# Pacing of the deferred scatters (kept token chunks and padding zeros) into the expert token table during the shared-expert steps

A Trainium2 kernel in raw Bass, reviewed for correctness before it was run.

## The reference

~~~python
import numpy as np
import jax
import jax.numpy as jnp
def _softmax(x, axis=-1):
    return jax.nn.softmax(x, axis=axis)
def _gelu(x):
    return jax.nn.gelu(x, approximate=True)
def _silu(x):
    return jax.nn.silu(x)
def _sigmoid(x):
    return jax.nn.sigmoid(x)
def _layernorm(x, axis=-1, eps=1e-05):
    m = jnp.mean(x, axis=axis, keepdims=True)
    v = jnp.var(x, axis=axis, keepdims=True)
    return (x - m) / jnp.sqrt(v + eps)
def _scatter_add(tgt, idx, src, axis=0):
    return tgt.at[idx].add(src)
def _segment_sum(src, seg, n):
    return jax.ops.segment_sum(src, seg, n)
kernel_name = 'mk_prb_d1_jaxref_r4_2e98cc'
def setup_inputs(seed: int=0):
    np.random.seed(seed)
    _w = jnp.asarray
    def _L0_attn_setup():
        import jax, jax.numpy as jnp
        import numpy as np
        import math
        DIM_EMB = 256
        KSQRT = math.sqrt(DIM_EMB)
        key = jax.random.key(seed)
        ks = jax.random.split(key, 7)
        b, t, e, d = (4, 1024, DIM_EMB, 256)
        s = 1.0 / math.sqrt(e)
        return {'x': jax.random.normal(ks[0], (b, t, e), dtype=jnp.float32), 'Wq': jax.random.normal(ks[1], (d, e), dtype=jnp.float32) * s, 'bq': jax.random.normal(ks[2], (d,), dtype=jnp.float32) * s, 'Wk': jax.random.normal(ks[3], (d, e), dtype=jnp.float32) * s, 'bk': jax.random.normal(ks[4], (d,), dtype=jnp.float32) * s, 'Wv': jax.random.normal(ks[5], (d, e), dtype=jnp.float32) * s, 'bv': jax.random.normal(ks[6], (d,), dtype=jnp.float32) * s}
    _L0_attn_in = _L0_attn_setup()
    def _L0_ffn_setup():
        import jax, jax.numpy as jnp
        import numpy as np
        DIM = 256
        MOE_HID = 128
        SHARED_HID = 512
        N_EXPERTS = 16
        TOP_K = 2
        NORM_TOPK_PROB = True
        key = jax.random.key(seed)
        ks = jax.random.split(key, 9)
        s = 0.02
        x = jax.random.normal(ks[0], (2, 256, DIM), dtype=jnp.float32)
        Wg = jax.random.normal(ks[1], (N_EXPERTS, DIM), dtype=jnp.float32) * s
        We_gate = jax.random.normal(ks[2], (N_EXPERTS, MOE_HID, DIM), dtype=jnp.float32) * s
        We_up = jax.random.normal(ks[3], (N_EXPERTS, MOE_HID, DIM), dtype=jnp.float32) * s
        We_down = jax.random.normal(ks[4], (N_EXPERTS, DIM, MOE_HID), dtype=jnp.float32) * s
        Ws_gate = jax.random.normal(ks[5], (SHARED_HID, DIM), dtype=jnp.float32) * s
        Ws_up = jax.random.normal(ks[6], (SHARED_HID, DIM), dtype=jnp.float32) * s
        Ws_down = jax.random.normal(ks[7], (DIM, SHARED_HID), dtype=jnp.float32) * s
        Wsg = jax.random.normal(ks[8], (1, DIM), dtype=jnp.float32) * s
        return {'x': x, 'Wg': Wg, 'We_gate': We_gate, 'We_up': We_up, 'We_down': We_down, 'Ws_gate': Ws_gate, 'Ws_up': Ws_up, 'Ws_down': Ws_down, 'Wsg': Wsg}
    _L0_ffn_in = _L0_ffn_setup()
    _d = {'L0_attn_x': _L0_attn_in['x'], 'L0_attn_Wq': _L0_attn_in['Wq'], 'L0_attn_bq': _L0_attn_in['bq'], 'L0_attn_Wk': _L0_attn_in['Wk'], 'L0_attn_bk': _L0_attn_in['bk'], 'L0_attn_Wv': _L0_attn_in['Wv'], 'L0_attn_bv': _L0_attn_in['bv'], 'L0_ffn_Wg': _L0_ffn_in['Wg'], 'L0_ffn_We_gate': _L0_ffn_in['We_gate'], 'L0_ffn_We_up': _L0_ffn_in['We_up'], 'L0_ffn_We_down': _L0_ffn_in['We_down'], 'L0_ffn_Ws_gate': _L0_ffn_in['Ws_gate'], 'L0_ffn_Ws_up': _L0_ffn_in['Ws_up'], 'L0_ffn_Ws_down': _L0_ffn_in['Ws_down'], 'L0_ffn_Wsg': _L0_ffn_in['Wsg']}
    _x0 = _d['L0_attn_x']
    _d['L0_attn_x'] = jax.random.normal(jax.random.fold_in(jax.random.key(seed), 1), (4, 1024, 256), dtype=_x0.dtype)
    del _x0
    return _d
def reference(L0_attn_x, L0_attn_Wq, L0_attn_bq, L0_attn_Wk, L0_attn_bk, L0_attn_Wv, L0_attn_bv, L0_ffn_Wg, L0_ffn_We_gate, L0_ffn_We_up, L0_ffn_We_down, L0_ffn_Ws_gate, L0_ffn_Ws_up, L0_ffn_Ws_down, L0_ffn_Wsg):
    def _L0_attn_ref(x, Wq, bq, Wk, bk, Wv, bv):
        import jax, jax.numpy as jnp
        import numpy as np
        import math
        DIM_EMB = 256
        KSQRT = math.sqrt(DIM_EMB)
        q = jnp.einsum('bte,de->btd', x, Wq) + bq
        k = jnp.einsum('bte,de->btd', x, Wk) + bk
        v = jnp.einsum('bte,de->btd', x, Wv) + bv
        dot = jnp.einsum('bqd,bkd->bqk', q, k) / KSQRT
        p = jax.nn.softmax(dot, axis=-1)
        z = jnp.einsum('bqk,bkd->bqd', p, v)
        return z
    def _L0_ffn_ref(x, Wg, We_gate, We_up, We_down, Ws_gate, Ws_up, Ws_down, Wsg):
        import jax, jax.numpy as jnp
        import numpy as np
        DIM = 256
        MOE_HID = 128
        SHARED_HID = 512
        N_EXPERTS = 16
        TOP_K = 2
        NORM_TOPK_PROB = True
        B, S, D = x.shape
        xt = x.reshape(-1, D)
        gates = jax.nn.softmax(xt @ Wg.T, axis=-1)
        scores, inds = jax.lax.top_k(gates, TOP_K)
        if NORM_TOPK_PROB:
            scores = scores / jnp.sum(scores, axis=-1, keepdims=True)
        g = jnp.einsum('td,ehd->teh', xt, We_gate)
        u = jnp.einsum('td,ehd->teh', xt, We_up)
        h = jax.nn.silu(g) * u
        y_all = jnp.einsum('teh,edh->ted', h, We_down)
        y_sel = jnp.take_along_axis(y_all, inds[:, :, None], axis=1)
        y = jnp.sum(y_sel * scores[:, :, None], axis=1)
        shared = jax.nn.silu(xt @ Ws_gate.T) * (xt @ Ws_up.T) @ Ws_down.T
        y = y + jax.nn.sigmoid(xt @ Wsg.T) * shared
        return y.reshape(B, S, D)
    x = L0_attn_x
    xn = _layernorm(x, axis=-1)
    x = x + _L0_attn_ref(xn, L0_attn_Wq, L0_attn_bq, L0_attn_Wk, L0_attn_bk, L0_attn_Wv, L0_attn_bv) + _L0_ffn_ref(xn, L0_ffn_Wg, L0_ffn_We_gate, L0_ffn_We_up, L0_ffn_We_down, L0_ffn_Ws_gate, L0_ffn_Ws_up, L0_ffn_Ws_down, L0_ffn_Wsg)
    return x
_drawn_inputs = setup_inputs
def setup_inputs(seed=0):
    import zlib
    import numpy as np
    out = dict(_drawn_inputs(seed))
    spreads = {}
    factors = {'L0_attn_bq': 47.474,
     'L0_attn_bk': 64.0,
     'L0_ffn_Wg': 7.174,
     'L0_ffn_We_gate': 6.738,
     'L0_ffn_We_up': 6.659,
     'L0_ffn_We_down': 6.641,
     'L0_ffn_Ws_gate': 4.715,
     'L0_ffn_Ws_up': 4.671,
     'L0_ffn_Ws_down': 4.686,
     'L0_ffn_Wsg': 8.0,
     'L0_attn_Wq': 3.081,
     'L0_attn_Wk': 2.711,
     'L0_attn_bv': 3.711}
    for name, (base, spread) in spreads.items():
        noise = np.random.default_rng([zlib.crc32(name.encode()), seed]).standard_normal(out[name].shape)
        drawn = base * np.exp(spread * noise) if base else spread * noise
        out[name] = jnp.asarray(drawn.astype(out[name].dtype))
    for name, factor in factors.items():
        out[name] = (out[name] * factor).astype(out[name].dtype)
    return out
~~~

## The kernel before

This version passed the check below.

Parts that the change does not touch are left out, as marked.

~~~python
from contextlib import ExitStack
import numpy as np
import concourse.bass as bass
from concourse import mybir
F32 = mybir.dt.float32
F32R = mybir.dt.float32r
BF16 = mybir.dt.bfloat16
I32 = mybir.dt.int32
U32 = mybir.dt.uint32
ALU = mybir.AluOpType
ACT = mybir.ActivationFunctionType
X = mybir.AxisListType.X
P = 128
NB, NT, D = 4, 1024, 256
TILES = NB * NT // P
BT = NT // P
KD = D // P
NE, HID = 16, 128
SH = 512
SJ = SH // P
TOPK = 2
CT = 4
CHUNK = CT * P
NCH = TILES // CT
BLOCKS = TOPK * TILES + NE
PAIRS = BLOCKS // 2
RC = NE + 2
EPS = 1e-5
XR = 4
KEEP = 4
XF = 4
BANK = 512
HI, LO = 0, 1
PASSES = ((HI, HI), (HI, LO), (LO, HI))
def shape_constants():
# ... lines 36 to 46 left out
    f = np.concatenate([
        np.eye(P, dtype=np.float32),
        np.tile(np.arange(NE, dtype=np.float32), (P, 1)),
        np.tile((np.arange(NE)[None, :] <= np.arange(NE)[:, None]).reshape(-1).astype(np.float32), (P, 1)),
        np.tile(np.arange(BLOCKS, dtype=np.float32), (P, 1)),
# ... lines 52 to 78 left out
def build(nc, x, Wq, bq, Wk, bk, Wv, bv, Wg, We_gate, We_up, We_down, Ws_gate, Ws_up, Ws_down, Wsg,
          const_f, const_b, out):
    ctx = ExitStack()
    with ctx:
# ... lines 83 to 94 left out
        EWC = 3 * D
# ... lines 96 to 150 left out
        CB = P + 2 + NE
# ... lines 152 to 184 left out
        ps = ctx.enter_context(nc.psum_tensor("ps", [P, 8, BANK], F32))
        xtab = nc.dram_tensor("xtab", ((BLOCKS + NE) * P, D), F32, kind="Internal").ap()
        ytab = nc.dram_tensor("ytab", (BLOCKS * P, D), F32, kind="Internal").ap()
        def sig(name):
            return Signal(ctx.enter_context(nc.semaphore(name)))
# ... lines 190 to 247 left out
        def product(dst, stationary, moving, waits, signal=None, steps=KD):
            n, total, ev = 0, steps * len(PASSES), None
            for k in range(steps):
                for a, b in PASSES:
# ... lines 252 to 258 left out
        def turn(dst, srcs, waits, signal):
            ev = None
            for n, s in enumerate(srcs):
                last = n == len(srcs) - 1
                ev = pe(waits if n == 0 else [],
                        lambda e, n=n, s=s: e.transpose(dst[:, n * P:(n + 1) * P], s, ident),
# ... lines 265 to 272 left out
        def turn_and_split(srcs, hi, lo, waits, scale=None, out_waits=()):
            b = turn_bank()
            n = len(srcs) * P
            ready = turn(ps[:, b, :], srcs, [*waits, t_free[b]], p_t)
            t_free[b] = split(ps[:, b, 0:n], hi, lo, [ready], scale=scale, out_waits=out_waits)
# ... lines 278 to 320 left out
        QT = TILES // 4
# ... lines 322 to 368 left out
                w = 2
                srcs = [stage_s[:, 2, r * SH + k * P:r * SH + (k + 1) * P]
                        for k in (2 * (n - 2 * KD), 2 * (n - 2 * KD) + 1) for r in range(KD)]
            cols = slice(n * BANK, (n + 1) * BANK)
            return turn_and_split(srcs, sw[:, HI, cols], sw[:, LO, cols], [(s_ss[w], 16)])
        ew_loaded, ew_ready = [None] * NE, [None] * NE
        def expert_load(x_):
            r = x_ % 2
            load(sp, stage_e[:, r, 0:D], We_gate[x_], s_se[r], [stage_free[r]])
            load(sp, stage_e[:, r, D:2 * D], We_up[x_], s_se[r])
            ew_loaded[x_] = load(sp, stage_e[:, r, 2 * D:3 * D].rearrange("p (r h) -> p r h", h=HID),
                                 We_down[x_].rearrange("(r p) h -> p r h", p=P), s_se[r])
        def expert_turn(x_, out_waits=()):
            r = x_ % 2
            srcs = [stage_e[:, r, n * D + k * P:n * D + (k + 1) * P] for k in range(KD) for n in range(2)]
            turn_and_split(srcs, ew[:, x_, HI, 0:2 * D], ew[:, x_, LO, 0:2 * D], [ew_loaded[x_]], out_waits=out_waits)
            srcs = [stage_e[:, r, 2 * D + n * P:2 * D + (n + 1) * P] for n in range(2)]
            ew_ready[x_] = turn_and_split(srcs, ew[:, x_, HI, 2 * D:], ew[:, x_, LO, 2 * D:], [], out_waits=out_waits)
            stage_free[r] = (p_t, p_t.count)
            if x_ + 2 < NE:
                expert_load(x_ + 2)
        d_small = sig("routing_step")
        p_small = sig("routing_product")
        def small(waits, fn):
            last = (d_small, d_small.count) if d_small.count else None
            return dve([*waits, last], fn, d_small)
        per = P // NE
        def chosen(top):
            for k in range(TOPK):
                b = small([top], lambda e, k=k: e.tensor_copy(ek[:, k, :], idx8[:, :, k]))
            g = small([], lambda e: e.tensor_tensor(gap[:, :], top8[:, :, 0], top8[:, :, 1], ALU.subtract))
            for k in range(TOPK):
                c = small([b, const_in], lambda e, k=k: e.tensor_tensor(
                    hot[:, k, :, :], iota_e.unsqueeze(1).to_broadcast([P, TILES, NE]),
                    ek[:, k, :].unsqueeze(2).to_broadcast([P, TILES, NE]), ALU.is_equal))
            both = small([c], lambda e: e.tensor_tensor(hot[:, 2, :, :], hot[:, 0, :, :], hot[:, 1, :, :], ALU.add))
            th = act([g], lambda e: e.activation(score[:, 0, :], gap[:, :], ACT.Tanh, scale=0.5), a_th)
            second = dve([th], lambda e: e.tensor_scalar(
                score[:, 1, :], score[:, 0, :], -0.5, 0.5, ALU.mult, ALU.add), d_sc)
            dve([second], lambda e: e.tensor_scalar(
                score[:, 0, :], score[:, 0, :], 0.5, 0.5, ALU.mult, ALU.add), d_sc)
            return both
        def counts(both):
            for n in range(TILES // per):
                t = pe([both, cb_in], lambda e, n=n: e.matmul(
                    ps[:, 7, n:n + 1], hot[:, 2, n * per:(n + 1) * per, :], ones, start=True, stop=True),
                    p_small if n == TILES // per - 1 else None)
            return small([t], lambda e: e.tensor_copy(
                tot_b[:, :, :], ps[:, 7, 0:TILES // per].unsqueeze(2).to_broadcast([P, TILES // per, P])))
        def ranks(tb):
            pe([down_free[0]], lambda e: e.matmul(ps[:, 6, :], earlier, hot[:, 2, :, :], start=True, stop=False))
            for n in range(TILES // per):
                r = pe([tb], lambda e, n=n: e.matmul(ps[:, 6, :], tot_b[:, n, :], cb_before[:, n, :],
                                                     start=False, stop=(n == TILES // per - 1)))
            for n in range(TILES // per):
                r = pe([tb], lambda e, n=n: e.matmul(ps[:, 7, 16:16 + NE], tot_b[:, n, :], same_e,
                                                     start=(n == 0), stop=(n == TILES // per - 1)),
                       p_small if n == TILES // per - 1 else None)
            return r
        def slots(r):
            a = small([r], lambda e: e.tensor_scalar(nblk_i[:, 0, :], ps[:, 7, 16:16 + NE], float(P - 1), None, ALU.add))
            a = small([a], lambda e: e.tensor_scalar(nblk_i[:, 1, :], nblk_i[:, 0, :], 7, None, ALU.logical_shift_right))
            nb = small([a], lambda e: e.tensor_copy(nblk[:, 0, :], nblk_i[:, 1, :]))
            tt = slot_tmp[:, 0:NE, :]
            a = small([nb], lambda e: e.tensor_tensor(
                tt, tri_e.rearrange("p (a b) -> p a b", b=NE),
                nblk[:, 0, :].unsqueeze(1).to_broadcast([P, NE, NE]), ALU.mult))
            a = small([a], lambda e: e.tensor_reduce(nblk[:, 1, :], tt, X, ALU.add))
            a = small([a], lambda e: e.tensor_tensor(nblk[:, 2, :], nblk[:, 1, :], nblk[:, 0, :], ALU.subtract))
            s = small([a], lambda e: e.scalar_tensor_tensor(
                out=slot_tmp[:, :, :], in0=nblk[:, 2, :].unsqueeze(1).to_broadcast([P, TILES, NE]), scalar=float(P),
                in1=ps[:, 6, :].rearrange("p (t n) -> p t n", n=NE), op0=ALU.mult, op1=ALU.add))
            blk2 = blk_tmp[:, 0:TILES, :]
            for k in range(TOPK):
                m = small([s], lambda e, k=k: e.tensor_tensor(blk2, slot_tmp[:, :, :], hot[:, k, :, :], ALU.mult))
                m = small([m], lambda e, k=k: e.tensor_reduce(slotf[:, k, :], blk2, X, ALU.add))
            slots_ready = small([m], lambda e: e.tensor_copy(slot[:, :, :], slotf[:, :, :]))
            return slots_ready
        def slots_without_tokens():
            t = small([], lambda e: e.scalar_tensor_tensor(
                out=pad_tmp[:, 0, :], in0=nblk[:, 0, :], scalar=-float(P), in1=ps[:, 7, 16:16 + NE],
                op0=ALU.mult, op1=ALU.add))
            t = small([], lambda e: e.tensor_scalar(pad_tmp[:, 0, :], pad_tmp[:, 0, :], p_minus_p, None, ALU.is_le))
            t = small([], lambda e: e.tensor_scalar(
                pad_tmp[:, 1, :], nblk[:, 1, :], float(P), p_minus_p, ALU.mult, ALU.add))
            t = small([], lambda e: e.tensor_tensor(pad_tmp[:, 1, :], pad_tmp[:, 1, :], nowhere, ALU.subtract))
            t = small([], lambda e: e.tensor_tensor(pad_tmp[:, 0, :], pad_tmp[:, 0, :], pad_tmp[:, 1, :], ALU.mult))
            pad_ready = small([], lambda e: e.tensor_tensor(pad[:, :], pad_tmp[:, 0, :], nowhere, ALU.add))
            return pad_ready
        def experts_of_blocks():
            m = small([], lambda e: e.tensor_tensor(
                blk_tmp[:, :, :], nblk[:, 1, :].unsqueeze(1).to_broadcast([P, BLOCKS, NE]),
                iota_b.unsqueeze(2).to_broadcast([P, BLOCKS, NE]), ALU.is_le))
            m = small([m], lambda e: e.tensor_reduce(blk_f[:, :], blk_tmp[:, :, :], X, ALU.add))
            blk_ready = small([m], lambda e: e.tensor_scalar(blk_e[:, :], blk_f[:, :], float(NE - 1), None, ALU.min))
            return blk_ready
        xT_ready = [None] * NCH
        xT_free = [None, None]
        s_sc = [[sig(f"scattered{n}") for n in range(CT)], [sig(f"scattered_kept{n}") for n in range(CT)]]
        chunk_normed = {}
        s_pad = sig("zeros_scattered")
        def tokens_normed(c):
            for n in range(CT):
                i = CT * c + n
                normed = norm(xn[:, n, :], acc[:, i, :], i, xn_free[n], d_xn)
            chunk_normed[c] = [normed]
        def chunk_tile(c, n):
            return xn_keep[:, CT * c + n, :] if c < KEEP else xn[:, n, :]
        def tokens_in(c):
            if c < KEEP:
                chunk_normed[c] = [ev for g in range(CT // 2 * c, CT // 2 * (c + 1)) for ev in pair_normed[g]]
            for k in range(KD):
                xT_ready[c] = turn_and_split(
                    [chunk_tile(c, n)[:, k * P:(k + 1) * P] for n in range(CT)],
                    xT[:, c % 2, HI, k, :], xT[:, c % 2, LO, k, :], chunk_normed[c],
                    out_waits=[xT_free[c % 2]])
            if c >= KEEP:
                for n in range(CT):
                    xn_free[n] = [(p_t, p_t.count)]
        def scatter(c):
            for n in range(CT):
                i = CT * c + n
                for k in range(TOPK):
                    ev = pool([slots_ready, table_zeroed, *chunk_normed[c]],
                              lambda e, i=i, n=n, k=k: e.indirect_dma_start(
                        out=xtab, out_offset=bass.IndirectOffsetOnAxis(ap=slot[:, k, i:i + 1], axis=0),
                        in_=chunk_tile(c, n), in_offset=None, bounds_check=BLOCKS * P - 1, oob_is_err=True),
                        s_sc[c < KEEP][n], 16)
                if c >= KEEP:
                    xn_free[n].append(ev)
        def scatter_zeros(x_):
            pool([pad_ready], lambda e: e.indirect_dma_start(
                out=xtab, out_offset=bass.IndirectOffsetOnAxis(ap=pad[:, x_:x_ + 1], axis=0),
                in_=zero[:, :], in_offset=None, bounds_check=(BLOCKS + NE) * P - 1, oob_is_err=True), s_pad, 16)
        p_g, p_u, a_sil, d_h, p_d, d_sh = (sig(n) for n in (
            "gate", "up", "silu", "hidden", "shared_down", "shared_added"))
        a_hh, d_hl = sig("hidden_hi"), sig("hidden_lo")
        h_free = [None, None]
        h_ready = [None] * SJ
        turns = [0]
        def gate_up(c, j):
            r = turns[0] % 2
            turns[0] += 1
            bg, bu = 2 + 2 * r, 3 + 2 * r
            gcol = lambda b, k: sw[:, b, k * SH + j * P:k * SH + (j + 1) * P]
            ucol = lambda b, k: sw[:, b, (KD + k) * SH + j * P:(KD + k) * SH + (j + 1) * P]
            mov = lambda b, k: xT[:, c % 2, b, k, :]
            gate = product(ps[:, bg, :], gcol, mov, [xT_ready[c], sw_up, gu_free[r]], p_g)
            up = product(ps[:, bu, :], ucol, mov, [], p_u)
            if j == SJ - 1:
                xT_free[c % 2] = up
            s = act([gate, h_free[r]], lambda e: e.activation(sil[:, r, :], ps[:, bg, :], ACT.Silu), a_sil)
            h = dve([s, up], lambda e: e.tensor_tensor(sil[:, r, :], sil[:, r, :], ps[:, bu, :], ALU.mult), d_h)
            gu_free[r] = h
            return j, r, h
        def hidden(j, r, h):
            hi = act([h, hT_free[0]], lambda e: e.activation(hT[:, HI, j, :], sil[:, r, :], ACT.Copy), a_hh)
            h_ready[j] = dve([hi], lambda e: e.tensor_tensor(
                hT[:, LO, j, :], sil[:, r, :], hT[:, HI, j, :].bitcast(F32), ALU.subtract), d_hl)
            h_free[r] = h_ready[j]
        def down(c, m):
            b = 6 + (m if slots_done else 0)
            for n in (2 * m, 2 * m + 1):
                st = lambda a, j, n=n: hT[:, a, j, n * P:(n + 1) * P]
                mo = lambda a, j: sw[:, a, 2 * KD * SH + j * D:2 * KD * SH + (j + 1) * D]
                done = product(ps[:, b, (n % 2) * D:(n % 2 + 1) * D], st, mo,
                               [h_ready[SJ - 1], sw_all, down_free[b - 6]] if n % 2 == 0 else [], p_d, steps=SJ)
            for n in (2 * m, 2 * m + 1):
                i = CT * c + n
                down_free[b - 6] = dve(
                    [done, gate_scored[i // QT], xT_ready[c]], lambda e, i=i, n=n, b=b: e.scalar_tensor_tensor(
                        out=acc[:, i, :], in0=ps[:, b, (n % 2) * D:(n % 2 + 1) * D],
                        scalar=score[:, 2, i:i + 1], in1=acc[:, i, :], op0=ALU.mult, op1=ALU.add), d_sh)
            hT_free[0] = done
        held, late, slots_done, kept_scattered = [], list(range(NE)), [], []
        def hidden_held():
            while held:
                hidden(*held.pop(0))
        def expert_next():
            if late and slots_done:
                x_ = late.pop(0)
                expert_turn(x_, [] if x_ < 8 else kept_scattered if x_ < 12 else [blk_ready, (d_sc, d_sc.count)])
        def step_up(c, j):
            held.append(gate_up(c, j))
            if j == 0 and KEEP <= c + 1 < NCH:
                tokens_normed(c + 1)
            if j >= 2 or (c, j) == (0, 1):
                hidden_held()
            if (c, j) == (0, 1):
                tokens_in(1)
            if c >= KEEP:
                expert_next()
        def step_down(c, m):
            down(c - 1, m)
            if m == 1:
                hidden_held()
                if c + 1 < NCH:
                    tokens_in(c + 1)
                    if slots_done:
                        scatter(c + 1)
                        for _ in range(min(2, len(to_scatter))):
                            to_scatter.pop(0)()
                        kept_scattered[:] = [(s, s.count) for s in s_sc[1]]
        steps = []
        for c in range(NCH):
            steps += [lambda c=c, j=j: step_up(c, j) for j in (0, 1)]
            if c > 0:
                steps += [lambda c=c, m=m: step_down(c, m) for m in range(2)]
            steps += [lambda c=c, j=j: step_up(c, j) for j in range(2, SJ)]
        gu_free = [None, None]
        stats(0)
        root(0)
        inverse_std(0)
        pair_norm(0)
        pair_norm(1)
        stats(1)
        root(1)
        inverse_std(1)
        for g in range(TILES // 2 + 1):
            if g < TILES // 2:
                if g < 6:
                    pair_norm(g + 2)
                pair_turn(g)
            if g == 0:
                router_ready = turn_router()
                down_free = [router_ready, None]
                stage_free = [router_ready] * 2
                expert_load(0)
                expert_load(1)
                table_zeroed = zero_rest()
                stats(2)
                root(2)
            elif g == 1:
                stats(3)
                root(3)
                inverse_std(2)
                inverse_std(3)
            elif 3 <= g <= 6:
                stats(g + 1)
                if g == 6:
                    root(4, 5, 6, 7)
                    inverse_std(4, 5, 6, 7)
            if 0 < g < 4:
                shared_weights(2 * g - 2)
                sw_all = shared_weights(2 * g - 1)
            if g == 2:
                sw_up = sw_all
                tokens_in(0)
            if g == 3:
                hT_free = [sw_all]
            if g > 0:
                done = logits(g - 1)
                if 2 * g % QT == 0:
                    top = best_experts(2 * g // QT - 1, done)
            if g == TILES // 2:
                both = chosen(top)
            if 5 < g < TILES // 2 - 2:
                pair_norm(g + 2)
            if g > 2:
                steps.pop(0)()
        counted = counts(both)
        steps.pop(0)()
        ranked = ranks(counted)
        slots_ready = slots(ranked)
        pad_ready = slots_without_tokens()
        to_scatter = [lambda c=c: scatter(c) for c in range(KEEP)]
        to_scatter += [lambda c=c: [scatter_zeros(x_) for x_ in range(c * NE // 2, (c + 1) * NE // 2)] for c in range(2)]
        to_scatter.pop(0)()
        down_free = [slots_ready, pad_ready]
        slots_done.append(True)
        steps.pop(0)()
        blk_ready = experts_of_blocks()
        while steps:
            steps.pop(0)()
        all_scattered = [(s, s.count) for s in (*s_sc[0], *s_sc[1], s_pad)]
        s_xg = [sig(f"block_loaded{n}") for n in range(XR)]
        s_yg = [sig(f"block_stored{n}") for n in range(XR)]
        p_bt, p_bg, p_bh, p_by = (sig(n) for n in ("blk_turned", "blk_gate_up", "blk_h_turned", "blk_down"))
        a_bs, d_bh = sig("blk_silu"), sig("blk_hidden")
        q_by = [sig("blk_copied_v"), sig("blk_copied_a")]
        bt_free = list(t_free)
        xg_free = [(p_t, p_t.count)] * XR
        xgT_ready, h_done, hgT_ready = [None] * PAIRS, [None] * PAIRS, [None] * PAIRS
        xgT_free = [(p_u, p_u.count)] * 2
        ew_all = ew_ready[NE - 1]
        expert_of = {}
        def blk_load(b):
            q = b % XR
            return load(sp, xg[:, q, :, :], xtab[b * 2 * P:(b + 1) * 2 * P, :].rearrange("(n p) d -> p n d", p=P),
                        s_xg[q], [*all_scattered, xg_free[q]])
        def blk_turn(b, loaded):
            r, q = b % 2, b % XR
            t = turn(ps[:, r, :], [xg[:, q, n, k * P:(k + 1) * P] for n in range(2) for k in range(KD)],
                     [loaded, bt_free[r]], p_bt)
            xg_free[q] = t
            bt_free[r] = split(ps[:, r, :], xgT[:, r, HI, :], xgT[:, r, LO, :], [t], out_waits=[xgT_free[r]])
            xgT_ready[b] = bt_free[r]
        def read_experts(e, b):
            _, values = nc.values_load_multi_w_load_instructions(
                blk_e[0:1, 2 * b:2 * b + 4], engines=[mybir.EngineType.PE], min_val=0, max_val=NE - 1,
                skip_runtime_bounds_check_because="the chip clamps each block's expert to the last one")
            for n, value in enumerate(values):
                expert_of[2 * b + n] = value
        def weights(b, n, part, c0, width):
            return ew[:, bass.ds(expert_of[2 * b + n], 1), part, c0:c0 + width].rearrange("p a c -> p (a c)")
        def blk_gate_up(b):
            r = b % 2
            if b % 2 == 0:
                pe([blk_ready], lambda e: read_experts(e, b))
            for n in range(2):
                for q, (k, (a, w)) in enumerate([(k, pw) for k in range(KD) for pw in PASSES]):
                    last = q == KD * len(PASSES) - 1
                    done = pe([xgT_ready[b], ew_all, bg_free[r]], lambda e, n=n, k=k, a=a, w=w, q=q, last=last: e.matmul(
                        ps[:, 2 + r, n * D:(n + 1) * D], xgT[:, r, a, (n * KD + k) * P:(n * KD + k + 1) * P],
                        weights(b, n, w, k * 2 * HID, 2 * HID), start=(q == 0), stop=last), p_bg if last else None)
            xgT_free[r] = done
            gu = ps[:, 2 + r, :].rearrange("p (n c) -> p n c", n=2)
            s = act([done, silg_free[r]], lambda e: e.activation(silg[:, r, :, :], gu[:, :, 0:HID], ACT.Silu), a_bs)
            h = dve([s, hg_free[r]], lambda e: e.tensor_tensor(
                hg[:, r, :, :], silg[:, r, :, :], gu[:, :, HID:2 * HID], ALU.mult), d_bh)
            silg_free[r] = bg_free[r] = h_done[b] = h
        def blk_hidden(b):
            r = b % 2
            t = turn(ps[:, 4 + r, :], [hg[:, r, n, :] for n in range(2)], [h_done[b], bh_free[r]], p_bh)
            hg_free[r] = t
            bh_free[r] = split(ps[:, 4 + r, 0:2 * P], hgT[:, r, HI, :], hgT[:, r, LO, :], [t], out_waits=[hgT_free[r]])
            hgT_ready[b] = bh_free[r]
        def blk_down(b):
            r, y = b % 2, b % XR
            for n in range(2):
                for q, (a, w) in enumerate(PASSES):
                    last = q == len(PASSES) - 1
                    done = pe([hgT_ready[b], by_free[r]], lambda e, n=n, a=a, w=w, q=q, last=last: e.matmul(
                        ps[:, 6 + r, n * D:(n + 1) * D], hgT[:, r, a, n * P:(n + 1) * P],
                        weights(b, n, w, 2 * D, D), start=(q == 0), stop=last), p_by if last else None)
            hgT_free[r] = done
            src = ps[:, 6 + r, :].rearrange("p (n c) -> p n c", n=2)
            if b % 2:
                by_free[r] = act([done, yg_free[y]], lambda e: e.activation(yg[:, y, :, :], src, ACT.Copy), q_by[1])
            else:
                by_free[r] = dve([done, yg_free[y]], lambda e: e.tensor_copy(yg[:, y, :, :], src), q_by[0])
            yg_free[y] = load(sp, ytab[b * 2 * P:(b + 1) * 2 * P, :].rearrange("(n p) d -> p n d", p=P),
                              yg[:, y, :, :], s_yg[y], [by_free[r]])
        SCALE = float(D) ** -0.5
        s_wq = [sig(f"qkv_w_loaded{n}") for n in range(3)]
        s_xr = sig("x_reloaded")
        d_xr, p_xr = sig("x_renormed"), sig("batch_turned")
        bq_ready = dve([bias_in], lambda e: e.tensor_scalar(bqs[:, :], bqk[:, 0, :], SCALE, None, ALU.mult),
                       sig("bq_scaled"))
        w_ready = [None] * 3
        xr_free = []
        batch = {"vf_free": []}
        def attention_weights(n):
            b, ld = n % 2, wqkv_in[n]
            t = turn(ps[:, b, :], [stage_qkv[n][:, r, k * P:(k + 1) * P] for k in range(KD) for r in range(KD)],
                     [ld, bt_free[b]], p_bt)
            w_ready[n] = bt_free[b] = split(
                ps[:, b, :], wqkv[:, HI, n, :, :].rearrange("p k d -> p (k d)"),
                wqkv[:, LO, n, :, :].rearrange("p k d -> p (k d)"), [t], scale=SCALE if n == 0 else None)
            if n == 1:
                xr_free.append(t)
        def batch_load(b, u):
            i = b * BT + u * CT
            batch["loaded"] = load(sp, xr[:, :, :], x_t[:, i:i + CT, :], s_xr, xr_free)
        def batch_norm(b, u):
            for n in range(CT):
                batch["normed"] = norm(xr[:, n, :], xr[:, n, :], b * BT + u * CT + n, [batch["loaded"]], d_xr)
        def batch_tokens(b, u, banks, free):
            normed = batch["normed"]
            cols = slice(u * CHUNK, (u + 1) * CHUNK)
            evs = []
            for k in range(KD):
                t = turn(ps[:, banks[k], :], [xr[:, n, k * P:(k + 1) * P] for n in range(CT)],
                         [normed, *free[k]], p_xr)
                evs.append(split(ps[:, banks[k], :], xbT[HI][:, k, cols], xbT[LO][:, k, cols], [t],
                                 out_waits=batch["xbT_free"]))
            xr_free[:] = [t]
            batch["xbT_ready"] = evs[-1]
            return evs
        def first_tokens(u):
            bt_free[:] = batch_tokens(0, u, (0, 1), [[bt_free[0]], [bt_free[1]]])
        prepare = {4: lambda: attention_weights(0), 6: lambda: attention_weights(1), 8: lambda: attention_weights(2),
                   12: lambda: batch_load(0, 0), 18: lambda: batch_norm(0, 0), 20: lambda: first_tokens(0),
                   22: lambda: batch_load(0, 1), 28: lambda: batch_norm(0, 1), 30: lambda: first_tokens(1)}
        loaded = {b: blk_load(b) for b in range(XR)}
        blk_turn(0, loaded[0])
        down(NCH - 1, 0)
        down(NCH - 1, 1)
        shared_done = (d_sh, d_sh.count)
        bg_free, bh_free, by_free = list(gu_free), list(gu_free), list(down_free)
        yg_free = [(p_d, p_d.count)] * XR
        hgT_free = [(p_d, p_d.count)] * 2
        silg_free = [(p_d, p_d.count)] * 2
        hg_free = [(p_d, p_d.count)] * 2
        batch["xbT_free"] = [(p_d, p_d.count)]
        wqkv_in = [load(sp, stage_qkv[n][:, :, :], w.rearrange("(r p) c -> p r c", p=P), s_wq[n], [(p_d, p_d.count)])
                   for n, w in enumerate((Wq, Wk, Wv))]
        blk_turn(1, loaded[1])
        for b in range(PAIRS + 2):
            if b < PAIRS:
                blk_gate_up(b)
            if b > 1:
# ... lines 771 to 935 left out
_INS = ["L0_attn_x", "L0_attn_Wq", "L0_attn_bq", "L0_attn_Wk", "L0_attn_bk", "L0_attn_Wv", "L0_attn_bv",
        "L0_ffn_Wg", "L0_ffn_We_gate", "L0_ffn_We_up", "L0_ffn_We_down", "L0_ffn_Ws_gate", "L0_ffn_Ws_up",
        "L0_ffn_Ws_down", "L0_ffn_Wsg"]
def kernel(**inputs):
# ... lines 940 to 948 left out
    for name, a in given:
        arrays[f"in_{name}"] = a
        args.append(nc.dram_tensor(f"in_{name}", a.shape, mybir.dt.from_np(a.dtype), kind="ExternalInput").ap())
    args.append(nc.dram_tensor("out_0", (NB * NT, D), F32, kind="ExternalOutput").ap())
# ... lines 953 to 956 left out
~~~

## The change

Once routing slots are known, the tokens of the four kept chunks and the zero rows that pad each expert's last block are still to be scattered into `xtab`. These jobs wait in `to_scatter` and are interleaved with the shared-expert pipeline. The change issues one deferred job after each later chunk's own scatter instead of up to two. This spreads the Pool queue's descriptor work more evenly and delays the current chunk's scatter less.

~~~diff
--- before.py
+++ after.py
@@ -565,10 +565,9 @@
                 if c + 1 < NCH:
                     tokens_in(c + 1)
                     if slots_done:
                         scatter(c + 1)
-                        for _ in range(min(2, len(to_scatter))):
-                            to_scatter.pop(0)()
+                        to_scatter.pop(0)()
                         kept_scattered[:] = [(s, s.count) for s in s_sc[1]]
         steps = []
         for c in range(NCH):
             steps += [lambda c=c, j=j: step_up(c, j) for j in (0, 1)]
~~~

## The check

The check is the build for the chip, then a run in the instruction-level simulator with its race detector on. The run must end, and the outputs must be finite and agree with the reference within bounds. The ways it can end:

A. it passes
B. a data race: two accesses to the same memory (SBUF, PSUM or DRAM) that nothing orders, a PSUM bank conflict among them
C. a semaphore race: a wait that different increments can meet, or an increment or clear that is not ordered with a wait and can change what the wait sees
D. deadlock or hang: instructions wait on each other for ever, whether the build finds the cycle, the simulator stops, or the run times out
E. NaN or inf turns up in an output or on the way
F. wrong values: finite, but they differ from the reference by more than the check allows
G. a read of memory that was never written or still holds another tile's data, or an access out of bounds
H. the build refuses the kernel: no space, an operand or instruction that the hardware rules do not allow, or a check of the builder such as low-precision accumulation
I. the chip stops the program with an error

## The review, before the run

**Jobs queued.** `to_scatter` holds four `scatter(c)` jobs (`KEEP = 4`) and two `scatter_zeros` jobs of eight experts each, six in all. `to_scatter.pop(0)()` issues `scatter(0)` at once, which leaves five.

**Trips that drain it.** `NCH = 8`. Chunk 0 gives 4 steps and every later chunk gives 6.
- The g loop pops one step for g = 3..16, which is 14 steps. One more follows `counts`, making 15.
- In the step order, down(2,1) is step 14 and up(2,3) is step 16. `slots_done.append(True)` comes just before step 16, so down(2,1) does not drain.
- A drain needs `m == 1`, `c + 1 < NCH` and `slots_done`. That leaves c = 3, 4, 5 and 6, four trips.
- The old code popped 2, 2, 1, 0 and emptied the list. The new code pops scatter(1), scatter(2), scatter(3) and the zeros of experts 0..7.
- The fifth job, the zeros of experts 8..15, is never issued. After `while steps:` nothing drains or tests the list.

**Does anything wait for the lost job?** `all_scattered` records `(s, s.count)` from jobs actually issued. `s_pad.count` is 8·16 = 128 instead of 256, so `blk_load` waits for 128 and proceeds. There is no deadlock, and no wait covers the missing rows.

**What those rows hold.** `xtab` is an Internal DRAM tensor.
- Token scatters write only occupied slots, 8192 rows.
- `zero_rest()` is not shown. By its name, and because token scatters wait on `table_zeroed`, it appears to clear the tail blocks that may be unused, from block `TOPK * TILES` = 64 onward. If it cleared everything, `scatter_zeros` would have no purpose.
- Padding inside lower blocks therefore depends on `scatter_zeros`. Experts average 512 rows, so expert 8 starts near row 4600, and several of experts 8..15 end below row 8192.
- A count divisible by 128 is unlikely, so each such expert leaves up to 127 rows unwritten.

**Who reads them.** `blk_load` loads every row of all `PAIRS` into `xg`. `blk_turn` transposes and splits them, and gate/up, Silu, hidden and down follow. The simulator's fill for unwritten memory is NaN, so NaN enters `xg`, PSUM, `xgT`, `hg` and `ytab`. Even if the final combine gathers only real slots and the transpose does not mix rows, NaN is in the instructions on the way. If the transpose is evaluated as a product with `ident`, NaN times zero also spreads to real tokens.

**Checked and found safe.**
- Reuse of kept tokens: experts 8..11 wait on `kept_scattered`. `expert_next` starts at c = 4 with four experts per chunk, so expert 8 comes at up(6,0). scatter(3) is now issued in down(5,1), which then refreshes `kept_scattered`. All four kept chunks are covered, 4·2·16 = 128 per semaphore, just in time.
- Semaphores: waits use the total issued, which the Trainium skill's page "DMA: Bandwidth & Descriptors" requires for all data to have landed. No partial-count wait is added.
- `xn` reuse: `xn_free[n].append(ev)` still follows scatter(c+1), which is unchanged.
- Zeros against `zero_rest`: earlier Pool scatters already waited on `table_zeroed`, and the queue order is kept.
- `pad` and `zero` are read later than before. Expert writes never waited on `s_pad` before either, so no overlap with them is implied.
- PSUM banks, shapes, dtypes and indices are untouched.

The place that deserves the least trust is the lone `to_scatter.pop(0)()`: four calls for five remaining jobs. The open question is how the failure is reported, as NaN in flight or as a read of never-written DRAM.

A 5%, B 2%, C 1%, D 1%, E 51%, F 3%, G 35%, H 1%, I 1%

Forecast: E

## The result

The version produced NaN or inf.

~~~text
NonfiniteError: xtab has 23552 nan elements, 35.9375%
~~~

## The repair

A later version passed the same check. Against the failing version:

~~~diff
--- before.py
+++ after.py
@@ -627,24 +627,26 @@
                 steps.pop(0)()
         counted = counts(both)
         steps.pop(0)()
         ranked = ranks(counted)
         slots_ready = slots(ranked)
         pad_ready = slots_without_tokens()
         to_scatter = [lambda c=c: scatter(c) for c in range(KEEP)]
         to_scatter += [lambda c=c: [scatter_zeros(x_) for x_ in range(c * NE // 2, (c + 1) * NE // 2)] for c in range(2)]
         to_scatter.pop(0)()
+        to_scatter.pop(0)()
         down_free = [slots_ready, pad_ready]
         slots_done.append(True)
         steps.pop(0)()
         blk_ready = experts_of_blocks()
         while steps:
             steps.pop(0)()
+        assert not to_scatter and not late
         all_scattered = [(s, s.count) for s in (*s_sc[0], *s_sc[1], s_pad)]
         s_xg = [sig(f"block_loaded{n}") for n in range(XR)]
         s_yg = [sig(f"block_stored{n}") for n in range(XR)]
         p_bt, p_bg, p_bh, p_by = (sig(n) for n in ("blk_turned", "blk_gate_up", "blk_h_turned", "blk_down"))
         a_bs, d_bh = sig("blk_silu"), sig("blk_hidden")
         q_by = [sig("blk_copied_v"), sig("blk_copied_a")]
         bt_free = list(t_free)
         xg_free = [(p_t, p_t.count)] * XR
         xgT_ready, h_done, hgT_ready = [None] * PAIRS, [None] * PAIRS, [None] * PAIRS
~~~

## Which parts matter

Each of these was run through the same check:

- only the part of the repair at lines 636 to 636 (from `down_free = [slots_ready, pad_ready]`) of the failing version: passed the check
- only the part of the repair at lines 642 to 642 (from `all_scattered = [(s, s.count) for s in (*s_sc[0], *s_sc[1], s_pad)]`) of the failing version: was refused by the build ("AssertionError:  /   line 953, in kernel: build(nc, *args) /   line 642, in build: assert not to_scatter and not late")

## Why

**The fault.** The change left more jobs in `to_scatter` than there were calls to issue them.

The list is built with `KEEP` = 4 jobs `scatter(c)` and two jobs of eight `scatter_zeros` each, six in all. The `to_scatter.pop(0)()` just after the list is built issues `scatter(0)`, so five remain. Every later pop sits in `step_down`, under `m == 1`, `c + 1 < NCH` and `slots_done`.

**Counting the pops.** `steps` holds four entries for c = 0 and six for each later c.
- The g loop pops one for g = 3 to 16, which is 14. One more is popped after `counts`.
- `step_down(2, 1)` is entry 14, so it runs before `slots_done.append(True)`.
- `step_down(7, 1)` fails `c + 1 < NCH` with `NCH` = 8.
- That leaves c = 3, 4, 5 and 6.

With `range(min(2, len(to_scatter)))` those trips issued 2, 2, 1 and 0 jobs and emptied the list. With one pop each they issue `scatter(1)`, `scatter(2)`, `scatter(3)` and the zeros of experts 0 to 7. The zeros of experts 8 to 15 are never issued.

**Why nothing stops earlier.** `all_scattered` takes `s.count` from jobs that were issued. The wait on `s_pad` is then for 8·16 = 128, not 256, and it is met. `blk_load` reads the table with padding rows among experts 8 to 15 never written.

**The message.** 23552 elements at 35.9375% make 65536 elements in all. That is 2·128·256, exactly one `blk_load` slice `xtab[b * 2 * P:(b + 1) * 2 * P, :]`, and not the whole table. 23552 / 256 is 92 whole rows out of 256. Whole rows fit the never-issued zero scatters, because the simulator fills unwritten memory with NaN. The check objects to the slice as it is loaded, before any arithmetic on that slice.

**The repair.** The second `to_scatter.pop(0)()` issues `scatter(1)` before the step loop goes on. Four jobs then remain for four calls, and the last zeros go out in `step_down(6, 1)`. With this line alone the kernel passed, so it is the cure. `all_scattered` then counts the missing increments as well, so the later loads wait for them.

The line `assert not to_scatter and not late` issues nothing. Alone, it was refused by the build with an `AssertionError`. That shows something was left over and turns the fault into a build error; it is a guard, not a cure. The assertion does not say which list was non-empty. The count above gives one job in `to_scatter`. It gives none in `late`, since `expert_next` runs sixteen times for c = 4 to 7.

**Not settled.** The message does not name the pair, and the 92 rows may be the padding of one expert or of two. The body of `zero_rest` is left out, so which table rows it clears is inferred. Restoring the old `min(2, ...)` loop is also known to pass, since the version before the change did.

## On a chip

The zero rows would be missing on a chip as well, and `blk_load` would feed whatever bytes DRAM holds there to the expert products. By the code those products keep each table row separate, so the harm depends on what the left-out combine reads and on whether stray NaN bytes spread through the transpose with `ident`. No page or run shown settles either point.

## The review in hindsight

The forecast and the cause were both right. The deciding step was to count both sides: "That leaves c = 3, 4, 5 and 6, four trips" against "which leaves five". It then named the lost job, the zeros of experts 8..15. It also saw that `s_pad.count` shrinks with the lost job, so "There is no deadlock, and no wait covers the missing rows", which ruled out a hang.

One detail went further than needed. The review followed NaN into "`xg`, PSUM, `xgT`, `hg` and `ytab`", whereas the message names `xtab` itself, with the size of one load that holds such rows. Its estimate that each such expert leaves "up to 127 rows unwritten" agrees with the 92 rows reported.

## What to carry to other kernels

When a change alters how many deferred jobs each loop trip issues, count the trips that really meet every guard and compare that number with the jobs still queued. A wait built from a running count of issued increments shrinks with the lost work, so it neither hangs nor notices. An assertion that the queue is empty after the last drain catches the miscount at build, as the run with that line alone showed.
